# A change to a kernel

A Trainium2 kernel in Tile for eight cores. Each change is traced through the code before it is run; then its result is given, and at the end why.

## The inputs

From the reference program:

~~~python
kernel_name = 'mk_sandwich_d1_jaxref_r2_9a5a61'
~~~

The reference program's inputs, by name, type and shape, before any split over the cores:

~~~text
L0_attn_x: bfloat16 [2, 4096, 512]
L0_attn_w_qkv: bfloat16 [1536, 512]
L0_attn_w_proj: bfloat16 [512, 512]
L0_attn_b_proj: bfloat16 [512]
L0_ffn_Wq: bfloat16 [512, 512]
L0_ffn_Wk: bfloat16 [512, 512]
L0_ffn_Wv: bfloat16 [512, 512]
L0_ffn_Wqa: bfloat16 [512, 64]
L0_ffn_Wqb: bfloat16 [64, 512]
L0_ffn_Wka: bfloat16 [512, 64]
L0_ffn_Wkb: bfloat16 [64, 512]
L0_ffn_Wg1a: bfloat16 [512, 16]
L0_ffn_Wg1b: bfloat16 [16, 512]
L0_ffn_bg1: bfloat16 [512]
L0_ffn_Wg2a: bfloat16 [512, 16]
L0_ffn_Wg2b: bfloat16 [16, 512]
L0_ffn_bg2: bfloat16 [512]
L0_ffn_We: bfloat16 [512, 4]
L0_ffn_Wga: bfloat16 [512, 64]
L0_ffn_Wgb: bfloat16 [64, 512]
L0_ffn_norm_w: bfloat16 [64]
L0_ffn_Wo: bfloat16 [512, 512]
~~~

## The kernel

This version passes the check below. Parts that the changes do not touch are left out, as marked.

~~~python
from concourse import mybir, bass
import concourse.tile as tile
F = mybir.ActivationFunctionType
A = mybir.AluOpType
X = mybir.AxisListType
f32 = mybir.dt.float32
bf = mybir.dt.bfloat16
NCH = 8
P = 128
D = 512
GROUPS = [list(range(8))]
LN_EPS = 1e-5
ATT_EPS = 1.1920928955078125e-07
P_ATT = "L0_attn_"
P_FFN = "L0_ffn_"
def input_shard_spec():
    return {"L0_attn_x": ("core_a", ("core_b", "hbm"), None)}
def kernel(tc, ins, outs):
    nc = tc.nc
    v, s, g, pe, sy = nc.vector, nc.scalar, nc.gpsimd, nc.tensor, nc.sync
    out = outs[0]
    pid = nc.vector.partition_id()
    def order(prev, cur):
        if prev is not None:
            tc.add_manual_dep(
                cur.ins,
                prev.ins.name,
                mybir.DependencyInfo(mybir.DependencyClass.NoSync, mybir.DependencyReason.DATA),
                reason="psum group order",
            )
        return cur
    with tc.sbuf_pool(name="const", bufs=1) as cp, \
# ... lines 33 to 35 left out
        def mm(shape=(P, 512), dt=f32):
            return pm.tile(list(shape), dt, tag="mm", name="mm")
        def pipe(fn, n, lag=1):
            live, i, step = [], 0, 0
            while live or i < n:
                if i < n and step % lag == 0:
                    live.append(fn(i))
                    i += 1
                step += 1
                keep = []
                for t in live:
                    try:
                        next(t)
                        keep.append(t)
                    except StopIteration:
                        pass
                live = keep
        early = tc.sbuf_pool(name="early", bufs=1)
        er = early.__enter__()
        xs = cp.tile([P, NCH, D], bf, name="xs")
        xv = ins["L0_attn_x"][0].rearrange("(c p) d -> p c d", p=P)
        wraw = er.tile([P, 16, D], bf, name="wraw")
        wqkv = ins["L0_attn_w_qkv"].rearrange("(o p) d -> p o d", p=P)
        def xload(i):
            sy.dma_start(out=xs[:, 2 * i:2 * i + 2, :], in_=xv[:, 2 * i:2 * i + 2, :])
        xload(0)
        sy.dma_start(out=wraw[:, 4:8, :], in_=wqkv[:, 4:8, :])
        sy.dma_start(out=wraw[:, 8:12, :], in_=wqkv[:, 8:12, :])
        for i in range(1, 4):
            xload(i)
        sy.dma_start(out=wraw[:, 0:4, :], in_=wqkv[:, 0:4, :])
        sy.dma_start(out=wraw[:, 12:16, :], in_=ins["L0_attn_w_proj"].rearrange("(o p) d -> p o d", p=P))
        def wload(name):
            t = cp.tile([P, 4, D], bf, name="w_" + name)
            sy.dma_start(out=t[:], in_=ins[P_FFN + name].rearrange("(k p) d -> p k d", p=P))
            return t
        wsm = cp.tile([P, 4, 260], bf, name="wsm")
        g.memset(wsm[:], 0.0)
        with nc.allow_non_contiguous_dma(reason="small weights"):
            for nm, c0, w in (("Wqa", 0, 64), ("Wka", 64, 64), ("Wga", 128, 64), ("Wg1a", 192, 16), ("Wg2a", 224, 16), ("We", 256, 4)):
                sy.dma_start(out=wsm[:, :, c0:c0 + w], in_=ins[P_FFN + nm].rearrange("(k p) d -> p k d", p=P))
        wb = cp.tile([P, 5, D], bf, name="wb")
        g.memset(wb[:], 0.0)
        wbq, wbk, wbg, wbz1, wbz2 = [wb[:, i, :] for i in range(5)]
        sy.dma_start(out=wb[0:64, 0, :], in_=ins[P_FFN + "Wqb"][:])
        sy.dma_start(out=wb[64:128, 1, :], in_=ins[P_FFN + "Wkb"][:])
        sy.dma_start(out=wb[0:64, 2, :], in_=ins[P_FFN + "Wgb"][:])
        sy.dma_start(out=wb[64:80, 3, :], in_=ins[P_FFN + "Wg1b"][:])
        sy.dma_start(out=wb[80:81, 3, :], in_=ins[P_FFN + "bg1"][:].unsqueeze(0))
        sy.dma_start(out=wb[96:112, 4, :], in_=ins[P_FFN + "Wg2b"][:])
        sy.dma_start(out=wb[112:113, 4, :], in_=ins[P_FFN + "bg2"][:].unsqueeze(0))
        bpc = cp.tile([P, 4], bf, name="bpc")
        with nc.allow_non_contiguous_dma(reason="bias column"):
            sy.dma_start(out=bpc[:], in_=ins["L0_attn_b_proj"].rearrange("(k p) -> p k", p=P))
        bpr = cp.tile([1, D], bf, name="bpr")
        sy.dma_start(out=bpr[:], in_=ins["L0_attn_b_proj"][:].unsqueeze(0))
        nw = cp.tile([P, 1], bf, name="nw")
        sy.dma_start(out=nw[0:64, :], in_=ins[P_FFN + "norm_w"][:].unsqueeze(1))
        sy.dma_start(out=nw[64:128, :], in_=ins[P_FFN + "norm_w"][:].unsqueeze(1))
        wq = wload("Wq")
        wo = wload("Wo")
        ident = cp.tile([P, P], bf, name="ident")
        lmask = cp.tile([P, P], bf, name="lmask")
        tm = cp.tile([P, P], bf, name="tm")
# ... lines 100 to 109 left out
        indh = cp.tile([P, 2], bf, name="indh")
# ... lines 111 to 113 left out
        bmask = cp.tile([P, 4], bf, name="bmask")
# ... lines 115 to 117 left out
        sel = cp.tile([4, 4, P], bf, name="sel")
        g.memset(sel[:], 1.0)
        g.affine_select(sel[:], sel[:], pattern=[[1, 4], [0, P]], compare_op=A.is_equal, fill=0.0, base=0, channel_multiplier=-1)
        ones1 = cp.tile([1, P], bf, name="ones1")
        g.memset(ones1[:], 1.0)
        onesb = cp.tile([P, P], bf, name="onesb")
        v.memset(onesb[:], 1.0)
        selrow = cp.tile([P, P], bf, name="selrow")
# ... lines 126 to 128 left out
        eps = cp.tile([P, 1], f32, name="eps")
        v.memset(eps[:], LN_EPS)
        hpow = cp.tile([P, 16], f32, name="hpow")
        v.memset(hpow[:, 0:8], -0.5)
        v.memset(hpow[:, 8:16], 0.5)
        mtab = cp.tile([P, 8, 4], f32, name="mtab")
# ... lines 135 to 138 left out
        mk = cp.tile([P, 4], f32, name="mk")
        v.tensor_copy(mk[:], mtab[:].rearrange("p a b -> p (a b)")[:, bass.ds(pid * 4, 4)])
        def rsqrt(dst, var, n, scale=1.0, inv=None, pool=True):
            t = wp.tile([P, 8], f32, tag="rs_t", name="rs_t")
            if pool:
                g.tensor_scalar(t[:, 0:n], var, float(scale), LN_EPS, op0=A.mult, op1=A.add)
                g.tensor_tensor(dst, t[:, 0:n], hpow[:, 0:n], op=A.pow)
                if inv is not None:
                    g.tensor_tensor(inv, t[:, 0:n], hpow[:, 8:8 + n], op=A.pow)
                return
            act(t[:, 0:n], var, F.Ln, bias=eps[:], scale=float(scale))
            act(dst, t[:, 0:n], F.Exp, scale=-0.5)
        def ln_stats(src, rs, pool=True):
            st = wp.tile([P, 6], f32, tag="ln_st", name="ln_st")
            mv = wp.tile([P, 2], f32, tag="ln_mv", name="ln_mv")
            v.bn_stats(st[:], src)
            v.bn_aggr(mv[:], st[:])
            rsqrt(rs, mv[:, 1:2], 1, pool=pool)
            return mv
        jk = er.tile([P, 4, D], bf, name="jk")
        wmean = er.tile([P, 12], f32, name="wmean")
        def centre(blk):
            for o in range(4):
                r = blk * 4 + o
                if o < 3:
                    v.tensor_scalar(jk[:, o, :], wraw[:, r, :], 1.0 / D, 0.0, op0=A.mult, op1=A.add, accum_out=wmean[:, r:r + 1])
                else:
                    s.activation(jk[:, o, :], wraw[:, r, :], F.Copy, scale=1.0 / D, accum_out=wmean[:, r:r + 1])
            for o in range(4):
                r = blk * 4 + o
                v.tensor_scalar(wraw[:, r, :], wraw[:, r, :], wmean[:, r:r + 1], None, op0=A.subtract)
        wT = er.tile([P, 4, 2048], bf, name="wT")
        cnt = [0]
        def evac(o_, i_):
            cnt[0] += 1
            if cnt[0] % 2:
                s.copy(o_, i_)
            else:
                v.tensor_copy(o_, i_)
        def wtrans(blk):
            for i in range(4):
                pt = mm((P, 512), bf)
                for o in range(4):
                    pe.transpose(pt[:, o * P:(o + 1) * P], wraw[:, blk * 4 + o, i * P:(i + 1) * P], ident[:])
                evac(wT[:, i, blk * 512:(blk + 1) * 512], pt[:])
        def transpose4(dst, src):
            pt = mm((P, 4, P), bf)
            for i in range(4):
                pe.transpose(pt[:, i, :], src[:, i * P:(i + 1) * P], ident[:])
            s.copy(dst, pt[:])
        xT = cp.tile([P, 4, NCH * P], bf, name="xT")
        cx0 = pa.tile([P, 2, 256], f32, tag="acc0", name="cx0")
        cx1 = pa.tile([P, 2, 256], f32, tag="acc1", name="cx1")
        cx = [cx0, cx1]
        vx_t = []
        for i in range(4):
            vx = er.tile([P, 4, 129], bf, name=f"vx{i}")
# ... lines 196 to 203 left out
        lgA = cp.tile([P, NCH, 4], f32, name="lgA")
        sdA = cp.tile([P, NCH], f32, name="sdA")
        def l1a(c):
            ts = slice(c * P, (c + 1) * P)
            if c > 1:
                transpose4(xT[:, :, ts], xs[:, c, :])
            st = wp.tile([P, 6], f32, tag="ln_st", name="ln_st")
            mv = wp.tile([P, 2], f32, tag="ln_mv", name="ln_mv")
            rs = wp.tile([P, 1], f32, tag="ln_rs", name="ln_rs")
            v.bn_stats(st[:], xs[:, c, :])
            v.bn_aggr(mv[:], st[:])
            rsqrt(rs[:], mv[:, 1:2], 1, inv=sdA[:, c:c + 1])
            yield
            kp = mm()
            for i in range(4):
                pe.matmul(kp[:], lhsT=xT[:, i, ts], rhs=wT[:, i, 512:1024], start=i == 0, stop=i == 3)
            kk = er.tile([P, D], bf, tag="kk", name="kk", bufs=4)
# ... lines 221 to 231 left out
            for gi in range(4):
                m = pe.matmul(cx[gi // 2][:, gi % 2, 0:129], lhsT=kk[:, gi * P:(gi + 1) * P], rhs=vx[:, gi, :],
                              start=(c == 0 and gi % 2 == 0), stop=(c == NCH - 1), skip_group_check=True)
                prev[gi // 2] = order(prev[gi // 2], m)
            yield
        pipe(l1a, NCH, 1)
        centre(0)
        wtrans(0)
        wtrans(3)
        csend = cp.tile([P, 4, 33], bf, name="csend")
        for b in range(2):
            for q in range(4):
                v.tensor_copy(csend[32 * q:32 * q + 32, 2 * b:2 * b + 2, 0:32], cx[b][32 * q:32 * q + 32, :, 32 * q:32 * q + 32])
            v.tensor_copy(csend[:, 2 * b:2 * b + 2, 32:33], cx[b][:, :, 128:129])
        call = er.tile([P, 8, 132], bf, name="call")
        with tc.collective(replica_groups=GROUPS, shared_outs=[call[:]], sems=1) as cc:
            (recv,) = cc.sems
            inc = cc.remote_dma_broadcast_einops(call[:], csend[:].rearrange("p a b -> p (a b)"), remote_sem=recv, repeat="R p f -> S p R f")
            cc.wait_inc(recv, inc, acquire=[call[:]])
        qT = er.tile([P, 4, NCH * P], bf, name="qT")
        for h in range(2):
            ts = slice(h * 512, (h + 1) * 512)
            for gi in range(4):
                qp = mm()
                for i in range(4):
                    pe.matmul(qp[:], lhsT=wT[:, i, gi * P:(gi + 1) * P], rhs=xT[:, i, ts], start=i == 0, stop=i == 3)
                s.activation(qT[:, gi, ts], qp[:], F.Relu)
        v.tensor_scalar(wq[:], wq[:], 0.125, None, op0=A.mult)
        v.tensor_scalar(wbq, wbq, 0.125, None, op0=A.mult)
        v.tensor_scalar(sdA[:], sdA[:], ATT_EPS, None, op0=A.mult)
        w2p = mm((P, 7, 4))
        for cb in range(4):
            for ob_ in range(4):
                pe.matmul(w2p[:, cb, :], lhsT=wraw[:, 12 + ob_, cb * P:(cb + 1) * P], rhs=wsm[:, ob_, 256:260], start=ob_ == 0, stop=ob_ == 3)
        for i in range(4):
            pe.matmul(w2p[:, 4, :], lhsT=onesb[:], rhs=wsm[:, i, 256:260], start=i == 0, stop=i == 3)
        for i in range(4):
            pe.matmul(w2p[0:1, 5, :], lhsT=bpc[:, i:i + 1], rhs=wsm[:, i, 256:260], start=i == 0, stop=i == 3)
        w2f = cp.tile([P, 4, 4], f32, name="w2f")
        w2 = cp.tile([P, 4, 8], bf, name="w2")
# ... lines 272 to 274 left out
        swe = cp.tile([P, 4], f32, name="swe")
        v.tensor_copy(swe[:], w2p[:, 4, :])
        bwf = cp.tile([1, 4], f32, name="bwf")
        bw = cp.tile([1, 8], bf, name="bw")
        v.tensor_copy(bwf[:], w2p[0:1, 5, :])
        v.tensor_copy(bw[:, 0:4], bwf[:])
        v.tensor_tensor(bw[:, 4:8], bwf[:], bw[:, 0:4], op=A.subtract)
        v.tensor_scalar(wo[:], wo[:], nw[:], None, op0=A.mult)
        csum = cp.tile([P, 132], f32, name="csum")
        half = (pid // 4) * (4 * 132)
        v.tensor_reduce(out=csum[:], in_=call[:].rearrange("p r f -> p (r f)")[:, bass.ds(half, 528)].rearrange("p (r f) -> p f r", r=4), op=A.add, axis=X.X)
        bd = cp.tile([P, 4, 4, 33], bf, name="bd")
        for gi in range(4):
            v.tensor_tensor(bd[:, gi], csum[:].rearrange("p (a b) -> p a b", a=4)[:, gi:gi + 1, :].to_broadcast([P, 4, 33]),
                            bmask[:].unsqueeze(2).to_broadcast([P, 4, 33]), op=A.mult)
        x1 = xs
        x3T = xT
        abs_ = cp.tile([P, 2, NCH * P], bf, name="abs")
        lgB = cp.tile([P, NCH, 8], f32, name="lgB")
        rs2 = cp.tile([P, NCH], f32, name="rs2")
        rs3 = cp.tile([P, NCH], f32, name="rs3")
        nbm = cp.tile([P, NCH], f32, name="nbm")
        sp1, sp2, tabl = [], [], []
        pre = None
        def act(*a_, **k_):
            return order(pre, s.activation(*a_, **k_))
        def resid_ln(pool, dst, yp, res, rs, onpool=True):
            mv = ln_stats(yp[:], rs, onpool)
            nb = wp.tile([P, 1], f32, tag="nb", name="nb")
            v.tensor_scalar(nb[:], mv[:, 0:1], rs, -1.0, op0=A.mult, op1=A.mult)
            yn = pool.tile([P, D], bf, tag="yn", name="yn", bufs=2)
            s.activation(yn[:], yp[:], F.Identity, bias=nb[:], scale=rs)
            g.tensor_tensor(dst, yn[:], res, op=A.add)
            return nb
        def l1b(c):
            ts = slice(c * P, (c + 1) * P)
            at = er.tile([P, D], bf, tag="at", name="at", bufs=4)
            for b in range(2):
                op = mm((P, 8, 33))
                for j in range(2):
                    gi = 2 * b + j
                    pe.matmul(op[:, 4 * j:4 * j + 4, :], lhsT=qT[:, gi, ts], rhs=bd[:, gi].rearrange("p a b -> p (a b)"), start=True, stop=True)
                z = wp.tile([P, 8], f32, tag="z", name="z")
                v.tensor_scalar(z[:], op[:, :, 32], sdA[:, c:c + 1], None, op0=A.add)
                v.reciprocal(z[:], z[:])
                v.tensor_tensor(at[:, b * 256:(b + 1) * 256].rearrange("p (a b) -> p a b", a=8), op[:, :, 0:32],
                                z[:].unsqueeze(2).to_broadcast([P, 8, 32]), op=A.mult)
            yield
            aT = er.tile([P, 4, P], bf, tag="aT", name="aT", bufs=6)
            transpose4(aT[:], at)
            yield
            yp = pa.tile([P, 512], f32, tag=f"acc{c % 2}", name="yp")
            pe.matmul(yp[:], lhsT=ones1[:], rhs=bpr[:], start=True, stop=False)
            for i in range(4):
                pe.matmul(yp[:], lhsT=aT[:, i, :], rhs=wT[:, i, 1536:2048], start=False, stop=i == 3)
            nb = resid_ln(er, x1[:, c, :], yp, xs[:, c, :], rs2[:, c:c + 1])
            yield
            mv = ln_stats(x1[:, c, :], rs3[:, c:c + 1])
            v.tensor_tensor(nbm[:, c:c + 1], nb[:], mv[:, 0:1], op=A.subtract)
            xn = er.tile([P, D], bf, tag="kk", name="xn", bufs=4)
            v.tensor_scalar(xn[:], x1[:, c, :], mv[:, 0:1], rs3[:, c:c + 1], op0=A.subtract, op1=A.mult)
            yield
            transpose4(x3T[:, :, ts], xn)
            yield
            lp = mm((P, 264))
            pv = order(None, pe.matmul(lp[:, 256:264], lhsT=ones1[:], rhs=bw[:], start=True, stop=False, skip_group_check=True))
            for i in range(4):
                pv = order(pv, pe.matmul(lp[:, 256:264], lhsT=aT[:, i, :], rhs=w2[:, i, :], start=False, stop=i == 3, skip_group_check=True))
            for m_ in range(2):
                for i in range(4):
                    pv = order(pv, pe.matmul(lp[:, m_ * P:(m_ + 1) * P], lhsT=wsm[:, i, m_ * P:(m_ + 1) * P], rhs=x3T[:, i, ts], start=False, stop=(i == 3 and m_ == 0), skip_group_check=True))
            pv = order(pv, pe.matmul(lp[:, P:2 * P], lhsT=selrow[:], rhs=onesb[:], start=False, stop=True, skip_group_check=True))
            s.copy(abs_[:, :, ts], lp[:, 0:256].rearrange("p (a b) -> p a b", a=2))
            v.tensor_copy(lgB[:, c, :], lp[:, 256:264])
            yield
            for (lst, w_, nm) in ((sp1, wbz1, "sp1"), (sp2, wbz2, "sp2")):
                zp = mm()
                pe.matmul(zp[:], lhsT=abs_[:, 1, ts], rhs=w_, start=True, stop=True)
                spt = cp.tile([P, D], bf, name=f"{nm}_{c}")
                tabl.append(s.activation(spt[:], zp[:], F.Softplus, scale=-1.0))
                lst.append(spt)
            yield
# ... lines 357 to 361 left out
        dp = late.__enter__()
        f1 = tc.sbuf_pool(name="f1", bufs=1, reuse_waits="tile")
        fp = f1.__enter__()
        wk = fp.tile([P, 4, D], bf, name="wk")
        wv = fp.tile([P, 4, D], bf, name="wv")
        sy.dma_start(out=wk[:], in_=ins[P_FFN + "Wk"].rearrange("(k p) d -> p k d", p=P))
        sy.dma_start(out=wv[:], in_=ins[P_FFN + "Wv"].rearrange("(k p) d -> p k d", p=P))
# ... lines 369 to 371 left out
        lg = cp.tile([P, NCH, 4], f32, name="lg")
# ... lines 373 to 375 left out
        lt_ = cp.tile([P, NCH, 4], f32, name="lt_")
# ... lines 377 to 379 left out
        lmx = cp.tile([P, NCH], f32, name="lmx")
        v.tensor_reduce(out=lmx[:], in_=lg[:], op=A.max, axis=X.X)
        oh = cp.tile([P, NCH, 4], f32, name="oh")
        v.tensor_tensor(oh[:], lg[:], lmx[:].unsqueeze(2).to_broadcast([P, NCH, 4]), op=A.is_equal)
        ld = cp.tile([P, NCH, 4], f32, name="ld")
        v.tensor_tensor(ld[:], lg[:], lmx[:].unsqueeze(2).to_broadcast([P, NCH, 4]), op=A.subtract)
        act(ld[:], ld[:], F.Exp)
        rw = cp.tile([P, NCH], f32, name="rw")
        v.tensor_reduce(out=rw[:], in_=ld[:], op=A.add, axis=X.X)
        v.reciprocal(rw[:], rw[:])
        ohb = cp.tile([P, NCH, 4], bf, name="ohb")
        v.tensor_copy(ohb[:], oh[:])
        rwoh = cp.tile([P, NCH, 4], bf, name="rwoh")
        v.tensor_tensor(rwoh[:], oh[:], rw[:].unsqueeze(2).to_broadcast([P, NCH, 4]), op=A.mult)
        ohh = cp.tile([P, NCH, 4, 2], bf, name="ohh")
        for h in range(2):
            v.tensor_scalar(ohh[:, :, :, h], oh[:], indh[:, h:h + 1], None, op0=A.mult)
        H = cp.tile([P, 20, 17], f32, name="H")
        v.memset(H[:, :, 16:17], 0.0)
        dd = cp.tile([P, 20, NCH], f32, name="dd")
        tme, m2, oTs = [], [], []
        S = dp.tile([P, NCH - 1, 1280], bf, name="S")
        send = dp.tile([P, 1300], bf, name="send")
        kg1T, kg2T, vs, last_exp = [], [], [], [None]
        def ph1(c):
            ts = slice(c * P, (c + 1) * P)
            kp = mm()
            for i in range(4):
                pe.matmul(kp[:], lhsT=x3T[:, i, ts], rhs=wk[:, i, :], start=i == 0, stop=i == 3)
            gm = mm()
            pe.matmul(gm[:], lhsT=tm[:], rhs=sp1[c][:], start=True, stop=True)
            eg = fp.tile([P, D], bf, tag="eg1", name="eg1", bufs=3)
            act(eg[:], gm[:], F.Exp, scale=-1.0)
            kg1 = fp.tile([P, D], bf, tag="kg1", name="kg1", bufs=3)
            v.tensor_tensor(kg1[:], kp[:], eg[:], op=A.mult)
            yield
            tp = mm((4, 2, P), bf)
            pe.transpose(tp[:, 0, :], ohb[:, c, :], ident[:])
            pe.transpose(tp[:, 1, :], rwoh[:, c, :], ident[:])
            oT = dp.tile([4, 2, P], bf, name=f"oT{c}")
# ... lines 420 to 428 left out
            t = dp.tile([P, P], bf, tag="tme", name="tme", bufs=8)
            v.tensor_tensor(t[:], Ep[:, 0, :], tm[:], op=A.mult)
            tme.append(t)
            t = dp.tile([P, P], bf, tag="m2", name="m2", bufs=8)
            v.tensor_tensor(t[:], Ep[:, 1, :], lmask[:], op=A.mult)
            m2.append(t)
            yield
            lp = mm((P, 8, 64))
            pe.matmul(lp[:], lhsT=abT[:, ts], rhs=wbk, start=True, stop=True)
            mx = wp.tile([P, 8], f32, tag="mx", name="mx")
            v.tensor_reduce(out=mx[:], in_=lp[:], op=A.max, axis=X.X)
            ls = fp.tile([P, 8, 64], f32, tag="ls", name="ls", bufs=3)
            v.tensor_tensor(ls[:], lp[:], mx[:].unsqueeze(2).to_broadcast([P, 8, 64]), op=A.subtract)
            e1 = fp.tile([P, 8, 64], bf, tag="e1", name="e1", bufs=3)
            act(e1[:], ls[:], F.Exp)
            sm = wp.tile([P, 8], f32, tag="sm", name="sm")
            v.tensor_reduce(out=sm[:], in_=e1[:], op=A.add, axis=X.X)
            v.reciprocal(sm[:], sm[:])
            v.tensor_scalar(sm[:], sm[:], rw[:, c:c + 1], None, op0=A.mult)
# ... lines 448 to 450 left out
            eg = fp.tile([P, D], bf, tag="eg2", name="eg2", bufs=3)
            last_exp[0] = act(eg[:], gm[:], F.Exp, scale=-1.0)
            kg2u = fp.tile([P, 8, 64], bf, tag="kg2u", name="kg2u", bufs=3)
            v.tensor_tensor(kg2u[:], e1[:], eg[:].rearrange("p (a b) -> p a b", a=8), op=A.mult)
            kg2 = fp.tile([P, D], bf, tag="kg2", name="kg2", bufs=3)
            g.tensor_tensor(kg2[:].rearrange("p (a b) -> p a b", a=8), kg2u[:], sm[:].unsqueeze(2).to_broadcast([P, 8, 64]), op=A.mult)
            yield
            t = dp.tile([P, 4, P], bf, tag="kg1T", name="kg1T", bufs=8)
# ... lines 459 to 461 left out
            for i in range(4):
                pe.matmul(vp[:], lhsT=x3T[:, i, ts], rhs=wv[:, i, :], start=i == 0, stop=i == 3)
            vt = dp.tile([P, D], bf, tag="vt", name="vt", bufs=8)
            s.copy(vt[:], vp[:])
            vs.append(vt)
            vm = fp.tile([P, 8, 4, 64], bf, tag="vm", name="vm", bufs=3)
            for e in range(4):
                v.tensor_scalar(vm[:, :, e, :], vt[:].rearrange("p (a b) -> p a b", a=8), oh[:, c, e:e + 1], None, op0=A.mult)
            yield
            t = dp.tile([P, 4, P], bf, tag="kg2T", name="kg2T", bufs=8)
            transpose4(t[:], kg2)
            kg2T.append(t)
            w0 = pa.tile([P, 512], f32, tag="acc0", name="w0")
            w1 = pa.tile([P, 512], f32, tag="acc1", name="w1")
# ... lines 476 to 497 left out
        cum = cp.tile([P, 16, 20], f32, name="cum")
        v.tensor_reduce(out=cum[:, 15, :], in_=H[:], op=A.add, axis=X.X)
        act(send[:, 1280:1300], cum[:, 15, :], F.Exp)
        f1.__exit__(None, None, None)
        f2 = tc.sbuf_pool(name="f2", bufs=1, reuse_waits="tile")
        fp = f2.__enter__()
        sall = nc.dram_tensor("sall", [8 * P, 1300], bf)
        with tc.collective(replica_groups=GROUPS, shared_outs=[sall[:]], sems=1) as cc:
            (recv,) = cc.sems
            inc = cc.remote_dma_broadcast_einops(sall[:], send[:], remote_sem=recv, repeat="R p f -> S (R p) f")
            cc.wait_inc(recv, inc, acquire=[sall[:]])
        sg, tabl2 = [], []
        for c in range(NCH):
            ts = slice(c * P, (c + 1) * P)
            gp = mm()
            pe.matmul(gp[:], lhsT=smT[:, ts], rhs=wbg, start=True, stop=True)
            t = dp.tile([P, D], bf, tag="sg", name="sg", bufs=8)
            tabl2.append(order(last_exp[0], s.activation(t[:], gp[:], F.Silu)))
# ... lines 516 to 521 left out
        for i in range(1, 15):
            v.tensor_tensor(cum[:, i, :], cum[:, i - 1, :], H[:, :, i], op=A.add)
        pex = cp.tile([P, 15, 20], f32, name="pex")
        act(pex[:], cum[:, 0:15, :], F.Exp)
        spre = []
        spid = sy.partition_id()
        for i in range(3):
            spre.append(fp.tile([P, 1300], bf, tag="ev", name="spre", bufs=4))
            sy.dma_start(out=spre[i][:], in_=sall[bass.ds((spid // 4) * (4 * P) + i * P, P), :])
        Sin = dp.tile([P, 20, 64], f32, name="Sin")
        tS = fp.tile([P, 20, 64], bf, tag="Sp", name="tS", bufs=1)
        dS = cp.tile([P, 20], f32, name="dS")
        def slot(i, a, b):
            return spre[i][:, a:b]
        v.tensor_scalar(Sin[:].rearrange("p a b -> p (a b)"), slot(0, 0, 1280), mk[:, 0:1], None, op0=A.mult)
        for i in (1, 2):
            v.tensor_scalar(dS[:], slot(i, 1280, 1300), -1.0, mk[:, i:i + 1], op0=A.add, op1=A.mult)
            v.tensor_scalar(dS[:], dS[:], 1.0, None, op0=A.add)
            v.tensor_tensor(tS[:], Sin[:], dS[:].unsqueeze(2).to_broadcast([P, 20, 64]), op=A.mult)
            v.scalar_tensor_tensor(Sin[:].rearrange("p a b -> p (a b)"), in0=slot(i, 0, 1280), scalar=mk[:, i:i + 1],
                                   in1=tS[:].rearrange("p a b -> p (a b)"), op0=A.mult, op1=A.add)
        def ph2(c):
            ts = slice(c * P, (c + 1) * P)
            qg = []
            for k, (spt, tmm) in enumerate(((sp1[c], tm), (sp2[c], tme[c]))):
                gT = mm((P, 4, P))
                for pr in range(4):
                    pe.matmul(gT[:, pr, :], lhsT=spt[:, pr * P:(pr + 1) * P], rhs=tmm[:], start=True, stop=True)
                eT = fp.tile([P, 4, P], bf, tag=f"eT{k}", name="eT", bufs=2)
# ... lines 551 to 559 left out
                t = fp.tile([P, 4, P], bf, tag=f"qg{k}", name="qg", bufs=2)
# ... lines 561 to 566 left out
            mkb = fp.tile([P, 4, P], bf, tag="mkb", name="mkb", bufs=2)
            s.copy(mkb[:], Mp[:])
            qm = fp.tile([P, 4, 4, P], bf, tag="qm", name="qm", bufs=2)
# ... lines 570 to 572 left out
            for k, (kT, q_, msk) in enumerate(((kg1T[c], qg[0], lmask), (kg2T[c], qg[1], m2[c]))):
                aps = [mm((P, 4, P)), mm((P, 4, P))]
                for pr in range(4):
                    for par in range(2):
                        o = 64 * par
                        pe.matmul(aps[par][:, pr, :], lhsT=kT[o:o + 64, pr, :], rhs=q_[o:o + 64, pr, :], start=True, stop=True, tile_position=(o, 0))
                for par in range(2):
                    t = fp.tile([P, 4, P], bf, tag=f"am{k}{par}", name="am", bufs=2)
                    v.tensor_tensor(t[:], aps[par][:], msk[:].unsqueeze(1).to_broadcast([P, 4, P]), op=A.mult)
                    am[k][par] = t
            St = fp.tile([P, 20, 64], bf, tag="St", name="St", bufs=2)
            Sp = fp.tile([P, 20, 64], bf, tag="Sp", name="Sp", bufs=1) if c else St
            g.tensor_tensor(Sp[:], Sin[:], pex[:, 2 * c, :].unsqueeze(2).to_broadcast([P, 20, 64]), op=A.mult)
            if c:
                v.tensor_tensor(St[:].rearrange("p a b -> p (a b)"), Sp[:].rearrange("p a b -> p (a b)"), S[:, c - 1, :], op=A.add)
            yield
            ob = fp.tile([P, 4, 2, 64], bf, tag="ob", name="ob", bufs=2)
            ss = wp.tile([P, 4, 2], f32, tag="ss", name="ss")
            if c % 2:
                ops_ = [mm((P, 4, 64)), mm((P, 4, 64))]
            else:
                ops_ = [pa.tile([P, 4, 64], f32, tag=f"acc{par}", name="op") for par in range(2)]
            pv = None
            for pr in range(4):
                for e in range(5):
                    for par in range(2):
                        o = 64 * par
                        lt = qg[0][o:o + 64, pr, :] if e == 4 else qm[o:o + 64, e, pr, :]
                        rt = St[o:o + 64, 16 + pr, :] if e == 4 else St[o:o + 64, pr * 4 + e, :]
                        pv = order(pv, pe.matmul(ops_[par][:, pr, :], lhsT=lt, rhs=rt, start=(pr == 0 and e == 0), stop=False, tile_position=(o, 0), skip_group_check=True))
            for pr in range(4):
                for par in range(2):
                    h = 2 * pr + par
                    for k in range(2):
                        pv = order(pv, pe.matmul(ops_[par][:, pr, :], lhsT=am[k][par][:, pr, :], rhs=vs[c][:, h * 64:h * 64 + 64], start=False, stop=(pr == 3 and k == 1), skip_group_check=True))
            yield
            for par in range(2):
                sq = fp.tile([P, 4, 64], bf, tag="sq", name="sq", bufs=2)
                act(sq[:], ops_[par][:], F.Square)
                v.tensor_reduce(out=ss[:, :, par], in_=sq[:], op=A.add, axis=X.X)
            rr = wp.tile([P, 8], f32, tag="rr", name="rr")
            rsqrt(rr[:], ss[:].rearrange("p a b -> p (a b)"), 8, scale=1.0 / 64, pool=False)
            gs = fp.tile([P, 4, 2, 64], bf, tag="gs", name="gs", bufs=2)
            v.tensor_tensor(gs[:].rearrange("p a b d -> p (a b) d"), sg[c][:].rearrange("p (a d) -> p a d", a=8), rr[:].unsqueeze(2).to_broadcast([P, 8, 64]), op=A.mult)
            for par in range(2):
                v.tensor_tensor(ob[:, :, par, :], ops_[par][:], gs[:, :, par, :], op=A.mult)
            yield
            oTt = fp.tile([P, 4, P], bf, tag="aT", name="oTt", bufs=2)
            transpose4(oTt[:], ob[:].rearrange("p a b d -> p (a b d)"))
            yield
            yp = mm()
            for i in range(4):
                pe.matmul(yp[:], lhsT=oTt[:, i, :], rhs=wo[:, i, :], start=i == 0, stop=i == 3)
            rsF = wp.tile([P, 1], f32, tag="ln_rs", name="rsF")
            resid_ln(fp, xs[:, c, :], yp, x1[:, c, :], rsF[:], onpool=False)
            yield
        pipe(ph2, NCH, 1)
        of = out.rearrange("b t d -> (b t) d").rearrange("(r c p) d -> c p r d", r=8, c=NCH, p=P)
        for js in ((0, 1, 2, 3), (4, 5), (6, 7)):
            ev = {j: fp.tile([P, 8, D], bf, tag="ev", name="ev", bufs=4) for j in js}
            with tc.collective(replica_groups=GROUPS, shared_outs=[ev[j][:] for j in js], sems=len(js)) as cc:
                incs = []
                for k, j in enumerate(js):
                    incs.append(cc.remote_dma_broadcast_einops(ev[j][:], xs[:, j, :], remote_sem=cc.sems[k], repeat="R p f -> S p R f"))
                for k, j in enumerate(js):
                    cc.wait_inc(cc.sems[k], incs[k], acquire=[ev[j][:]])
            for j in js:
                sy.dma_start(out=of[j], in_=ev[j][:])
        f2.__exit__(None, None, None)
        late.__exit__(None, None, None)
~~~

## The check

Each version is built for the chip and then run in the instruction-level simulator with its race detector on. The run must end, and the outputs must be finite and agree with the reference within bounds. A version can fail by a data race, a semaphore race, a deadlock, NaN or inf, wrong values, a read of memory that it has not written, or a refusal by the build. The simulator fills memory that was never written with NaN and refuses most reads of bytes that still belong to an earlier tile. Tile gives a tile its slot at its first write; tiles of one tag take their slots in the order in which the code first writes them, while other ready work may be reordered; a deadlock over slots is found when the kernel is built. The race detector takes semaphore waits and drains, with what follows from them, as order. Queue order serves between TensorE's matmuls and transposes, except in the row-tile case below; on another engine it does not order a compute instruction's write after an earlier compute instruction's read, whatever the distance. It also counts as data races, when nothing orders them, two engines on one PSUM bank and 32-partition quadrant, reads included; two matmuls from different row tiles of one tiling mode into one bank and quadrant; and two Pool instructions in which different Q7 cores both read or both write the same 16 partitions, the cores being counted from each operand's start partition. A wait on an engine's compute instruction covers its earlier compute instructions. Most reads of SBUF or PSUM bytes last written under another tensor's name are refused, padding included.

## Change 1, to the kernel above

~~~diff
--- before.py
+++ after.py
@@ -70,12 +70,12 @@
             sy.dma_start(out=t[:], in_=ins[P_FFN + name].rearrange("(k p) d -> p k d", p=P))
             return t
         wsm = cp.tile([P, 4, 260], bf, name="wsm")
-        g.memset(wsm[:], 0.0)
+        v.memset(wsm[:], 0.0)
         with nc.allow_non_contiguous_dma(reason="small weights"):
             for nm, c0, w in (("Wqa", 0, 64), ("Wka", 64, 64), ("Wga", 128, 64), ("Wg1a", 192, 16), ("Wg2a", 224, 16), ("We", 256, 4)):
                 sy.dma_start(out=wsm[:, :, c0:c0 + w], in_=ins[P_FFN + nm].rearrange("(k p) d -> p k d", p=P))
         wb = cp.tile([P, 5, D], bf, name="wb")
-        g.memset(wb[:], 0.0)
+        v.memset(wb[:], 0.0)
         wbq, wbk, wbg, wbz1, wbz2 = [wb[:, i, :] for i in range(5)]
         sy.dma_start(out=wb[0:64, 0, :], in_=ins[P_FFN + "Wqb"][:])
         sy.dma_start(out=wb[64:128, 1, :], in_=ins[P_FFN + "Wkb"][:])
@@ -139,7 +139,7 @@
         mk = cp.tile([P, 4], f32, name="mk")
         v.tensor_copy(mk[:], mtab[:].rearrange("p a b -> p (a b)")[:, bass.ds(pid * 4, 4)])
         def rsqrt(dst, var, n, scale=1.0, inv=None, pool=True):
-            t = wp.tile([P, 8], f32, tag="rs_t", name="rs_t")
+            t = wp.tile([P, 8], f32, tag="rs_t", name="rs_t", bufs=8)
             if pool:
                 g.tensor_scalar(t[:, 0:n], var, float(scale), LN_EPS, op0=A.mult, op1=A.add)
                 g.tensor_tensor(dst, t[:, 0:n], hpow[:, 0:n], op=A.pow)
@@ -149,8 +149,8 @@
             act(t[:, 0:n], var, F.Ln, bias=eps[:], scale=float(scale))
             act(dst, t[:, 0:n], F.Exp, scale=-0.5)
         def ln_stats(src, rs, pool=True):
-            st = wp.tile([P, 6], f32, tag="ln_st", name="ln_st")
-            mv = wp.tile([P, 2], f32, tag="ln_mv", name="ln_mv")
+            st = wp.tile([P, 6], f32, tag="ln_st", name="ln_st", bufs=8)
+            mv = wp.tile([P, 2], f32, tag="ln_mv", name="ln_mv", bufs=8)
             v.bn_stats(st[:], src)
             v.bn_aggr(mv[:], st[:])
             rsqrt(rs, mv[:, 1:2], 1, pool=pool)
@@ -207,8 +207,8 @@
             ts = slice(c * P, (c + 1) * P)
             if c > 1:
                 transpose4(xT[:, :, ts], xs[:, c, :])
-            st = wp.tile([P, 6], f32, tag="ln_st", name="ln_st")
-            mv = wp.tile([P, 2], f32, tag="ln_mv", name="ln_mv")
+            st = wp.tile([P, 6], f32, tag="ln_st", name="ln_st", bufs=8)
+            mv = wp.tile([P, 2], f32, tag="ln_mv", name="ln_mv", bufs=8)
             rs = wp.tile([P, 1], f32, tag="ln_rs", name="ln_rs")
             v.bn_stats(st[:], xs[:, c, :])
             v.bn_aggr(mv[:], st[:])
@@ -235,30 +235,6 @@
                 prev[gi // 2] = order(prev[gi // 2], m)
             yield
         pipe(l1a, NCH, 1)
-        centre(0)
-        wtrans(0)
-        wtrans(3)
-        csend = cp.tile([P, 4, 33], bf, name="csend")
-        for b in range(2):
-            for q in range(4):
-                v.tensor_copy(csend[32 * q:32 * q + 32, 2 * b:2 * b + 2, 0:32], cx[b][32 * q:32 * q + 32, :, 32 * q:32 * q + 32])
-            v.tensor_copy(csend[:, 2 * b:2 * b + 2, 32:33], cx[b][:, :, 128:129])
-        call = er.tile([P, 8, 132], bf, name="call")
-        with tc.collective(replica_groups=GROUPS, shared_outs=[call[:]], sems=1) as cc:
-            (recv,) = cc.sems
-            inc = cc.remote_dma_broadcast_einops(call[:], csend[:].rearrange("p a b -> p (a b)"), remote_sem=recv, repeat="R p f -> S p R f")
-            cc.wait_inc(recv, inc, acquire=[call[:]])
-        qT = er.tile([P, 4, NCH * P], bf, name="qT")
-        for h in range(2):
-            ts = slice(h * 512, (h + 1) * 512)
-            for gi in range(4):
-                qp = mm()
-                for i in range(4):
-                    pe.matmul(qp[:], lhsT=wT[:, i, gi * P:(gi + 1) * P], rhs=xT[:, i, ts], start=i == 0, stop=i == 3)
-                s.activation(qT[:, gi, ts], qp[:], F.Relu)
-        v.tensor_scalar(wq[:], wq[:], 0.125, None, op0=A.mult)
-        v.tensor_scalar(wbq, wbq, 0.125, None, op0=A.mult)
-        v.tensor_scalar(sdA[:], sdA[:], ATT_EPS, None, op0=A.mult)
         w2p = mm((P, 7, 4))
         for cb in range(4):
             for ob_ in range(4):
@@ -279,14 +255,39 @@
         v.tensor_copy(bwf[:], w2p[0:1, 5, :])
         v.tensor_copy(bw[:, 0:4], bwf[:])
         v.tensor_tensor(bw[:, 4:8], bwf[:], bw[:, 0:4], op=A.subtract)
+        centre(0)
+        wtrans(0)
+        csend = cp.tile([P, 4, 33], bf, name="csend")
+        for b in range(2):
+            for q in range(4):
+                v.tensor_copy(csend[32 * q:32 * q + 32, 2 * b:2 * b + 2, 0:32], cx[b][32 * q:32 * q + 32, :, 32 * q:32 * q + 32])
+            v.tensor_copy(csend[:, 2 * b:2 * b + 2, 32:33], cx[b][:, :, 128:129])
+        call = er.tile([P, 8, 132], bf, name="call")
+        with tc.collective(replica_groups=GROUPS, shared_outs=[call[:]], sems=1) as cc:
+            (recv,) = cc.sems
+            inc = cc.remote_dma_broadcast_einops(call[:], csend[:].rearrange("p a b -> p (a b)"), remote_sem=recv, repeat="R p f -> S p R f")
+            cc.wait_inc(recv, inc, acquire=[call[:]])
+        qT = er.tile([P, 4, NCH * P], bf, name="qT")
+        for h in range(2):
+            ts = slice(h * 512, (h + 1) * 512)
+            for gi in range(4):
+                qp = mm()
+                for i in range(4):
+                    pe.matmul(qp[:], lhsT=wT[:, i, gi * P:(gi + 1) * P], rhs=xT[:, i, ts], start=i == 0, stop=i == 3)
+                s.activation(qT[:, gi, ts], qp[:], F.Relu)
+        wtrans(3)
+        v.tensor_scalar(wq[:], wq[:], 0.125, None, op0=A.mult)
+        v.tensor_scalar(wbq, wbq, 0.125, None, op0=A.mult)
+        v.tensor_scalar(sdA[:], sdA[:], ATT_EPS, None, op0=A.mult)
         v.tensor_scalar(wo[:], wo[:], nw[:], None, op0=A.mult)
-        csum = cp.tile([P, 132], f32, name="csum")
-        half = (pid // 4) * (4 * 132)
-        v.tensor_reduce(out=csum[:], in_=call[:].rearrange("p r f -> p (r f)")[:, bass.ds(half, 528)].rearrange("p (r f) -> p f r", r=4), op=A.add, axis=X.X)
-        bd = cp.tile([P, 4, 4, 33], bf, name="bd")
-        for gi in range(4):
-            v.tensor_tensor(bd[:, gi], csum[:].rearrange("p (a b) -> p a b", a=4)[:, gi:gi + 1, :].to_broadcast([P, 4, 33]),
-                            bmask[:].unsqueeze(2).to_broadcast([P, 4, 33]), op=A.mult)
+        with tc.high_priority():
+            csum = cp.tile([P, 132], f32, name="csum")
+            half = (pid // 4) * (4 * 132)
+            v.tensor_reduce(out=csum[:], in_=call[:].rearrange("p r f -> p (r f)")[:, bass.ds(half, 528)].rearrange("p (r f) -> p f r", r=4), op=A.add, axis=X.X)
+            bd = cp.tile([P, 4, 4, 33], bf, name="bd")
+            for gi in range(4):
+                v.tensor_tensor(bd[:, gi], csum[:].rearrange("p (a b) -> p a b", a=4)[:, gi:gi + 1, :].to_broadcast([P, 4, 33]),
+                                bmask[:].unsqueeze(2).to_broadcast([P, 4, 33]), op=A.mult)
         x1 = xs
         x3T = xT
         abs_ = cp.tile([P, 2, NCH * P], bf, name="abs")
@@ -300,12 +301,13 @@
             return order(pre, s.activation(*a_, **k_))
         def resid_ln(pool, dst, yp, res, rs, onpool=True):
             mv = ln_stats(yp[:], rs, onpool)
-            nb = wp.tile([P, 1], f32, tag="nb", name="nb")
+            yield None
+            nb = wp.tile([P, 1], f32, tag="nb", name="nb", bufs=8)
             v.tensor_scalar(nb[:], mv[:, 0:1], rs, -1.0, op0=A.mult, op1=A.mult)
             yn = pool.tile([P, D], bf, tag="yn", name="yn", bufs=2)
             s.activation(yn[:], yp[:], F.Identity, bias=nb[:], scale=rs)
-            g.tensor_tensor(dst, yn[:], res, op=A.add)
-            return nb
+            v.tensor_tensor(dst, yn[:], res, op=A.add)
+            yield nb
         def l1b(c):
             ts = slice(c * P, (c + 1) * P)
             at = er.tile([P, D], bf, tag="at", name="at", bufs=4)
@@ -320,14 +322,17 @@
                 v.tensor_tensor(at[:, b * 256:(b + 1) * 256].rearrange("p (a b) -> p a b", a=8), op[:, :, 0:32],
                                 z[:].unsqueeze(2).to_broadcast([P, 8, 32]), op=A.mult)
             yield
-            aT = er.tile([P, 4, P], bf, tag="aT", name="aT", bufs=6)
+            aT = er.tile([P, 4, P], bf, tag="aT", name="aT", bufs=8)
             transpose4(aT[:], at)
             yield
             yp = pa.tile([P, 512], f32, tag=f"acc{c % 2}", name="yp")
             pe.matmul(yp[:], lhsT=ones1[:], rhs=bpr[:], start=True, stop=False)
             for i in range(4):
                 pe.matmul(yp[:], lhsT=aT[:, i, :], rhs=wT[:, i, 1536:2048], start=False, stop=i == 3)
-            nb = resid_ln(er, x1[:, c, :], yp, xs[:, c, :], rs2[:, c:c + 1])
+            st_ = resid_ln(er, x1[:, c, :], yp, xs[:, c, :], rs2[:, c:c + 1])
+            next(st_)
+            yield
+            nb = next(st_)
             yield
             mv = ln_stats(x1[:, c, :], rs3[:, c:c + 1])
             v.tensor_tensor(nbm[:, c:c + 1], nb[:], mv[:, 0:1], op=A.subtract)
@@ -399,7 +404,7 @@
         dd = cp.tile([P, 20, NCH], f32, name="dd")
         tme, m2, oTs = [], [], []
         S = dp.tile([P, NCH - 1, 1280], bf, name="S")
-        send = dp.tile([P, 1300], bf, name="send")
+        send = cp.tile([P, 1300], bf, name="send")
         kg1T, kg2T, vs, last_exp = [], [], [], [None]
         def ph1(c):
             ts = slice(c * P, (c + 1) * P)
@@ -410,7 +415,7 @@
             pe.matmul(gm[:], lhsT=tm[:], rhs=sp1[c][:], start=True, stop=True)
             eg = fp.tile([P, D], bf, tag="eg1", name="eg1", bufs=3)
             act(eg[:], gm[:], F.Exp, scale=-1.0)
-            kg1 = fp.tile([P, D], bf, tag="kg1", name="kg1", bufs=3)
+            kg1 = fp.tile([P, D], bf, tag="kg1", name="kg1", bufs=4)
             v.tensor_tensor(kg1[:], kp[:], eg[:], op=A.mult)
             yield
             tp = mm((4, 2, P), bf)
@@ -438,7 +443,9 @@
             mx = wp.tile([P, 8], f32, tag="mx", name="mx")
             v.tensor_reduce(out=mx[:], in_=lp[:], op=A.max, axis=X.X)
             ls = fp.tile([P, 8, 64], f32, tag="ls", name="ls", bufs=3)
-            v.tensor_tensor(ls[:], lp[:], mx[:].unsqueeze(2).to_broadcast([P, 8, 64]), op=A.subtract)
+            s.copy(ls[:], lp[:])
+            g.tensor_tensor(ls[:], ls[:], mx[:].unsqueeze(2).to_broadcast([P, 8, 64]), op=A.subtract)
+            yield
             e1 = fp.tile([P, 8, 64], bf, tag="e1", name="e1", bufs=3)
             act(e1[:], ls[:], F.Exp)
             sm = wp.tile([P, 8], f32, tag="sm", name="sm")
@@ -465,8 +472,11 @@
             s.copy(vt[:], vp[:])
             vs.append(vt)
             vm = fp.tile([P, 8, 4, 64], bf, tag="vm", name="vm", bufs=3)
-            for e in range(4):
-                v.tensor_scalar(vm[:, :, e, :], vt[:].rearrange("p (a b) -> p a b", a=8), oh[:, c, e:e + 1], None, op0=A.mult)
+            v8 = vt[:].rearrange("p (a b) -> p a b", a=8)
+            for e in range(2):
+                v.tensor_scalar(vm[:, :, e, :], v8, oh[:, c, e:e + 1], None, op0=A.mult)
+            act(vm[:, :, 2, :], v8, F.Copy, scale=oh[:, c, 2:3])
+            g.tensor_tensor(vm[:, :, 3, :], v8, ohb[:, c, 3:4].unsqueeze(2).to_broadcast([P, 8, 64]), op=A.mult)
             yield
             t = dp.tile([P, 4, P], bf, tag="kg2T", name="kg2T", bufs=8)
             transpose4(t[:], kg2)
@@ -501,11 +511,12 @@
         f1.__exit__(None, None, None)
         f2 = tc.sbuf_pool(name="f2", bufs=1, reuse_waits="tile")
         fp = f2.__enter__()
-        sall = nc.dram_tensor("sall", [8 * P, 1300], bf)
-        with tc.collective(replica_groups=GROUPS, shared_outs=[sall[:]], sems=1) as cc:
+        evb = fp.tile([P, 4 * 8 * D], bf, name="evb")
+        sall = evb[:, 0:8 * 1300]
+        with tc.collective(replica_groups=GROUPS, shared_outs=[sall], sems=1) as cc:
             (recv,) = cc.sems
-            inc = cc.remote_dma_broadcast_einops(sall[:], send[:], remote_sem=recv, repeat="R p f -> S (R p) f")
-            cc.wait_inc(recv, inc, acquire=[sall[:]])
+            inc = cc.remote_dma_broadcast_einops(sall.rearrange("p (r f) -> p r f", r=8), send[:], remote_sem=recv, repeat="R p f -> S p R f")
+            cc.wait_inc(recv, inc, acquire=[sall])
         sg, tabl2 = [], []
         for c in range(NCH):
             ts = slice(c * P, (c + 1) * P)
@@ -523,23 +534,26 @@
             v.tensor_tensor(cum[:, i, :], cum[:, i - 1, :], H[:, :, i], op=A.add)
         pex = cp.tile([P, 15, 20], f32, name="pex")
         act(pex[:], cum[:, 0:15, :], F.Exp)
-        spre = []
-        spid = sy.partition_id()
-        for i in range(3):
-            spre.append(fp.tile([P, 1300], bf, tag="ev", name="spre", bufs=4))
-            sy.dma_start(out=spre[i][:], in_=sall[bass.ds((spid // 4) * (4 * P) + i * P, P), :])
-        Sin = dp.tile([P, 20, 64], f32, name="Sin")
-        tS = fp.tile([P, 20, 64], bf, tag="Sp", name="tS", bufs=1)
-        dS = cp.tile([P, 20], f32, name="dS")
-        def slot(i, a, b):
-            return spre[i][:, a:b]
-        v.tensor_scalar(Sin[:].rearrange("p a b -> p (a b)"), slot(0, 0, 1280), mk[:, 0:1], None, op0=A.mult)
-        for i in (1, 2):
-            v.tensor_scalar(dS[:], slot(i, 1280, 1300), -1.0, mk[:, i:i + 1], op0=A.add, op1=A.mult)
-            v.tensor_scalar(dS[:], dS[:], 1.0, None, op0=A.add)
-            v.tensor_tensor(tS[:], Sin[:], dS[:].unsqueeze(2).to_broadcast([P, 20, 64]), op=A.mult)
-            v.scalar_tensor_tensor(Sin[:].rearrange("p a b -> p (a b)"), in0=slot(i, 0, 1280), scalar=mk[:, i:i + 1],
-                                   in1=tS[:].rearrange("p a b -> p (a b)"), op0=A.mult, op1=A.add)
+        Sin = dp.tile([P, 20, 64], bf, name="Sin")
+        pidg = nc.gpsimd.partition_id()
+        with tc.high_priority():
+            dS = cp.tile([P, 2, 20], f32, name="dS")
+            wgt = cp.tile([P, 20], f32, name="wgt")
+            uS = [fp.tile([P, 20, 64], bf, tag="St", name="uS", bufs=2) for _ in range(2)]
+            sb = (pid // 4) * (4 * 1300)
+            sbg = (pidg // 4) * (4 * 1300)
+            for i in (1, 2):
+                d = dS[:, i - 1, :]
+                v.tensor_scalar(d, sall[:, bass.ds(sb + (i * 1300 + 1280), 20)], -1.0, mk[:, i:i + 1], op0=A.add, op1=A.mult)
+                v.tensor_scalar(d, d, 1.0, None, op0=A.add)
+            v.tensor_tensor(wgt[:], dS[:, 0, :], dS[:, 1, :], op=A.mult)
+            v.tensor_scalar(wgt[:], wgt[:], mk[:, 0:1], None, op0=A.mult)
+            v.tensor_scalar(dS[:, 1, :], dS[:, 1, :], mk[:, 1:2], None, op0=A.mult)
+            g.tensor_tensor(uS[0][:], sall[:, bass.ds(sbg + 1300, 1280)].rearrange("p (a b) -> p a b", b=64), dS[:, 1, :].unsqueeze(2).to_broadcast([P, 20, 64]), op=A.mult)
+            v.tensor_tensor(uS[1][:], sall[:, bass.ds(sb, 1280)].rearrange("p (a b) -> p a b", b=64), wgt[:].unsqueeze(2).to_broadcast([P, 20, 64]), op=A.mult)
+            v.scalar_tensor_tensor(Sin[:].rearrange("p a b -> p (a b)"), in0=sall[:, bass.ds(sb + 2600, 1280)], scalar=mk[:, 2:3],
+                                   in1=uS[1][:].rearrange("p a b -> p (a b)"), op0=A.mult, op1=A.add)
+            v.tensor_tensor(Sin[:], Sin[:], uS[0][:], op=A.add)
         def ph2(c):
             ts = slice(c * P, (c + 1) * P)
             qg = []
@@ -578,7 +592,11 @@
                         pe.matmul(aps[par][:, pr, :], lhsT=kT[o:o + 64, pr, :], rhs=q_[o:o + 64, pr, :], start=True, stop=True, tile_position=(o, 0))
                 for par in range(2):
                     t = fp.tile([P, 4, P], bf, tag=f"am{k}{par}", name="am", bufs=2)
-                    v.tensor_tensor(t[:], aps[par][:], msk[:].unsqueeze(1).to_broadcast([P, 4, P]), op=A.mult)
+                    src_ = aps[par]
+                    if k == 0:
+                        src_ = fp.tile([P, 4, P], bf, tag="amx", name="amx", bufs=2)
+                        s.copy(src_[:], aps[par][:])
+                    v.tensor_tensor(t[:], src_[:], msk[:].unsqueeze(1).to_broadcast([P, 4, P]), op=A.mult)
                     am[k][par] = t
             St = fp.tile([P, 20, 64], bf, tag="St", name="St", bufs=2)
             Sp = fp.tile([P, 20, 64], bf, tag="Sp", name="Sp", bufs=1) if c else St
@@ -586,12 +604,8 @@
             if c:
                 v.tensor_tensor(St[:].rearrange("p a b -> p (a b)"), Sp[:].rearrange("p a b -> p (a b)"), S[:, c - 1, :], op=A.add)
             yield
-            ob = fp.tile([P, 4, 2, 64], bf, tag="ob", name="ob", bufs=2)
-            ss = wp.tile([P, 4, 2], f32, tag="ss", name="ss")
-            if c % 2:
-                ops_ = [mm((P, 4, 64)), mm((P, 4, 64))]
-            else:
-                ops_ = [pa.tile([P, 4, 64], f32, tag=f"acc{par}", name="op") for par in range(2)]
+            ss = wp.tile([P, 8], f32, tag="ss", name="ss")
+            ops_ = [pa.tile([P, 4, 64], f32, tag=f"acc{par}", name="op") for par in range(2)]
             pv = None
             for pr in range(4):
                 for e in range(5):
@@ -605,38 +619,44 @@
                     h = 2 * pr + par
                     for k in range(2):
                         pv = order(pv, pe.matmul(ops_[par][:, pr, :], lhsT=am[k][par][:, pr, :], rhs=vs[c][:, h * 64:h * 64 + 64], start=False, stop=(pr == 3 and k == 1), skip_group_check=True))
-            yield
+            os_ = fp.tile([P, 4, 2, 64], bf, tag="os", name="os", bufs=2)
             for par in range(2):
-                sq = fp.tile([P, 4, 64], bf, tag="sq", name="sq", bufs=2)
-                act(sq[:], ops_[par][:], F.Square)
-                v.tensor_reduce(out=ss[:, :, par], in_=sq[:], op=A.add, axis=X.X)
+                s.copy(os_[:, :, par, :], ops_[par][:])
+            yield
+            o8 = os_[:].rearrange("p a b d -> p (a b) d")
+            sq = fp.tile([P, 8, 64], bf, tag="sq", name="sq", bufs=1)
+            act(sq[:], o8, F.Square)
+            v.tensor_reduce(out=ss[:], in_=sq[:], op=A.add, axis=X.X)
             rr = wp.tile([P, 8], f32, tag="rr", name="rr")
-            rsqrt(rr[:], ss[:].rearrange("p a b -> p (a b)"), 8, scale=1.0 / 64, pool=False)
-            gs = fp.tile([P, 4, 2, 64], bf, tag="gs", name="gs", bufs=2)
-            v.tensor_tensor(gs[:].rearrange("p a b d -> p (a b) d"), sg[c][:].rearrange("p (a d) -> p a d", a=8), rr[:].unsqueeze(2).to_broadcast([P, 8, 64]), op=A.mult)
-            for par in range(2):
-                v.tensor_tensor(ob[:, :, par, :], ops_[par][:], gs[:, :, par, :], op=A.mult)
+            rsqrt(rr[:], ss[:], 8, scale=1.0 / 64, pool=False)
+            ob = fp.tile([P, 8, 64], bf, tag="ob", name="ob", bufs=2)
+            v.tensor_tensor(ob[:], o8, sg[c][:].rearrange("p (a d) -> p a d", a=8), op=A.mult)
+            g.tensor_tensor(ob[:], ob[:], rr[:].unsqueeze(2).to_broadcast([P, 8, 64]), op=A.mult)
             yield
             oTt = fp.tile([P, 4, P], bf, tag="aT", name="oTt", bufs=2)
-            transpose4(oTt[:], ob[:].rearrange("p a b d -> p (a b d)"))
+            transpose4(oTt[:], ob[:].rearrange("p a d -> p (a d)"))
             yield
             yp = mm()
             for i in range(4):
                 pe.matmul(yp[:], lhsT=oTt[:, i, :], rhs=wo[:, i, :], start=i == 0, stop=i == 3)
-            rsF = wp.tile([P, 1], f32, tag="ln_rs", name="rsF")
-            resid_ln(fp, xs[:, c, :], yp, x1[:, c, :], rsF[:], onpool=False)
+            rsF = wp.tile([P, 1], f32, tag="rsF", name="rsF")
+            st_ = resid_ln(fp, xs[:, c, :], yp, x1[:, c, :], rsF[:], onpool=False)
+            next(st_)
+            yield
+            next(st_)
             yield
         pipe(ph2, NCH, 1)
         of = out.rearrange("b t d -> (b t) d").rearrange("(r c p) d -> c p r d", r=8, c=NCH, p=P)
-        for js in ((0, 1, 2, 3), (4, 5), (6, 7)):
-            ev = {j: fp.tile([P, 8, D], bf, tag="ev", name="ev", bufs=4) for j in js}
-            with tc.collective(replica_groups=GROUPS, shared_outs=[ev[j][:] for j in js], sems=len(js)) as cc:
+        evs = [evb[:, i * 8 * D:(i + 1) * 8 * D] for i in range(4)]
+        for js, st_ in (((0, 1), "a"), ((2, 3), "b"), ((4, 5), "a"), ((6, 7), "b")):
+            ev = {j: evs[j % 4] for j in js}
+            with tc.collective(replica_groups=GROUPS, shared_outs=[ev[j] for j in js], sems=len(js), stream=st_) as cc:
                 incs = []
                 for k, j in enumerate(js):
-                    incs.append(cc.remote_dma_broadcast_einops(ev[j][:], xs[:, j, :], remote_sem=cc.sems[k], repeat="R p f -> S p R f"))
+                    incs.append(cc.remote_dma_broadcast_einops(ev[j].rearrange("p (r f) -> p r f", r=8), xs[:, j, :], remote_sem=cc.sems[k], repeat="R p f -> S p R f"))
                 for k, j in enumerate(js):
-                    cc.wait_inc(cc.sems[k], incs[k], acquire=[ev[j][:]])
+                    cc.wait_inc(cc.sems[k], incs[k], acquire=[ev[j]])
             for j in js:
-                sy.dma_start(out=of[j], in_=ev[j][:])
+                sy.dma_start(out=of[j], in_=ev[j].rearrange("p (r f) -> p r f", r=8))
         f2.__exit__(None, None, None)
         late.__exit__(None, None, None)
~~~

### Trace

1. Hunks in order.
 - The `wsm` and `wb` memsets move from Pool to DVE.
 - `rs_t`, `ln_st`, `ln_mv` get `bufs=8` (tiny tiles in `wp`).
 - The `w2p` block moves ahead of `centre(0)`; `wtrans(3)` moves after the `qT` loop.
 - `csum`/`bd` are wrapped in `tc.high_priority()`.
 - `resid_ln` becomes a generator, `nb` gets 8 slots, and its last add moves to DVE.
 - `l1b` gains a stage, and `aT` goes from 6 to 8 slots.
 - `send` moves from `dp` to `cp`.
 - `ph1`: `kg1` goes from 3 to 4 slots, `ls` is made by ACT then Pool, one `yield` is added, and `vm` is split over DVE, ACT and Pool.
 - `sall` turns from DRAM into a slice of the new SBUF tile `evb`; the `Sin` recurrence is rewritten with `uS` in tag `St`.
 - `ph2`: new `amx` and `os`, `ops_` always in `acc0`/`acc1`, `ob` by DVE and Pool, split residual.
 - Final gather: four collectives of two chunks on streams "a" and "b", in slices of `evb`.

2. Does any moved block read something not yet made? The `w2p` matmuls read `wraw[:, 12 + ob_, ...]`, `wsm`, `onesb` and `bpc`, all loaded or set far above. `centre` is called in print with block 0 only, and it writes `wraw` rows 0 to 3, not 12 to 15. `wtrans(3)` fills `wT[..., 1536:2048]`, first read by `yp` in `l1b`, still later. `wtrans(0)` precedes `qT`. Lines 272 to 274, which make `w2`, are left out. The printed lines supply every input that the `w2p` matmuls name.

3. `resid_ln` as a generator. First `next(st_)` runs `ln_stats` and stops at `yield None`; the second makes `nb`, `yn` and the add, and returns `nb`. In `l1b` this gives `nb = next(st_)` the tile, not None. In `ph2` both halves run before the final `yield`. Neither caller drops the second half, so `x1[:, c, :]` and the final `xs[:, c, :]` are written.

4. Slots in the longer `l1b`. Stages: 0 `at`, 1 `aT`, 2 `yp`, 3 `nb`, 4 `xn`, 5 transpose, 6 `lp`, 7 softplus. `aT` of chunk 0 is written at step 1 and last read at step 6. `pipe` runs the oldest chunk first, so at step 6 chunk 5 writes the sixth `aT` after chunk 0's read: 8 slots suffice. `yp` of chunk 0 holds `acc0` from step 2 to 3; chunk 2 asks for it at step 4. `mv` and `nb` cross one stage each with 8 slots. No tile here waits on a later one.

5. `ph1` with its extra stage: does `kg1` deadlock? The `kg1` transpose follows the fifth yield; a state use in the left-out lines 476 to 497 would be stage 6. Taking stage 6, chunk 4's `kg1` at step 4 wants chunk 0's slot, freed at step 6. That write waits while holding `kp[4]` in `mm`; chunk 0's stage 6 needs `kg2`, made at step 4, and a later `mm` slot, not `kg1[4]`. Other ready work may pass the waiting write. So it is a delay with no cycle, provided `mm` has another slot beside those of `kp[4]` and `kp[5]`. Tag `mm` is already needed twice at once by `aps`, so it has at least two; a third is not shown in the print. `kg2` is made in stage 4 and used in stage 6, and `ls` crosses one stage with 3 slots.

6. Operands in `ph1`. `s.copy(ls[:], lp[:])` reads PSUM on ACT; the Pool subtract reads only `ls` and `mx`, both SBUF, so the rule that GpSimd has no PSUM access holds. `lp` is also read by the DVE max; Tile serializes two engines on one bank. `vm` quarters 0 and 1 come from DVE, 2 from ACT with a `[P, 1]` scale `oh[:, c, 2:3]`, 3 from Pool with `ohb`; the Trainium skill's ScalarE page allows a per-partition pointer scale. All four values of `e` are written once. One-hot values are exact in bf16. The in-place Pool operations start at partition 0 and keep each core on its own 16 partitions.

7. `send` and `evb`. `send` lives in `cp` under one name, and `send[:, 1280:1300]` is still written before the collective. `evb` has 4·8·512 = 16384 elements, 32768 bytes, the same as the four old `ev` slots of 8192 bytes. `sall` is 10400 elements; its view is `[128, 8, 1300]`, matching `"R p f -> S p R f"`, the pattern `call` used with `[128, 8, 132]`. Could a peer write `evb` while this core still uses those bytes for `f1` tiles? `shared_outs=[sall]` declares the region to the collective as `shared_outs=[call[:]]` did, and `evb` takes its slot at that first write, after the `f1` releases.

8. Dynamic reads of `sall`. `sb` is 0 or 5200. The largest read is 5200 + 2600 + 1300 = 9100, under 10400, and the wait acquired the whole slice. Pool uses its own `pidg`, DVE uses `pid`. All starts are even bytes, fit for bf16.

9. Is the new `Sin` the same function? Old: s0·mk0, then times d1 plus s1·mk1, then times d2 plus s2·mk2. New: `wgt` = d1·d2·mk0 is taken before `dS[:, 1, :]` is overwritten with d2·mk1. Then `uS[0]` = s1·d2·mk1, `uS[1]` = s0·wgt, and the sum adds s2·mk2. The terms agree. `Sin` is now bf16, but it is consumed by a product rounded to bf16 in `Sp`, so the added error is of the same size as one already present.

10. Tag `St`: `uS[0]`, `uS[1]`, then `St` of chunk 0. Both `uS` are read only by the three `Sin` operations, which need no `St`. Chunk 0's `St` needs `Sin`, which follows anyway. The first two slots free themselves.

11. `ph2` PSUM. `ops_` of every chunk use `acc0` and `acc1`; of the 64-row matmuls, `par` 0 writes one bank from row tile 0, `par` 1 the other from row tile 64, so two row tiles of one tiling mode never share a bank. The copies into `os_` are in the same stage, so chunk c+1's first matmuls wait only on those. `os_` `[P, 4, 2, 64]` flattened gives head 2·pr + par, as `ss` had. `yp` in `mm` is held over one stage, but its reader depends only on statistics of that same `yp`.

12. `ph2` arithmetic: `ob` = o·silu, then times `rr` on Pool, all SBUF. `amx` is filled by ACT before its DVE read, only for `k == 0`; for `k == 1` `src_` stays `aps[par]`. `rsF` has its own tag, so `ln_rs` keeps one size and use.

13. Space in the late phase: `Sin` −2560, `gs` −2048, `amx` +2048, `os` +2048; `send` merely changes pool. Net is near zero. Early growth is `aT` 2048 plus `send` 2600 and small tiles; the total cannot be formed, and growth is small.

14. Final gather. (0,1) covers `evb` 0 to 8191 and (2,3) covers 8192 to 16383. Both overlap `sall`, whose readers are recorded on the same tile, so the ready signal must follow them. (4,5) reuses the slices of (0,1) after the `of[0]`, `of[1]` DMAs read them; likewise (6,7). Is a semaphore shared between overlapping collectives? Each has its own two `cc.sems`, and the two in flight carry different stream names. How `stream` orders its signals is not visible; a semaphore or ordering fault there remains possible but is not shown.

15. Weighing: no step reached a failure. The riskiest new access is the peers' write of chunks 0 to 2 over `sall` bytes; `shared_outs=[ev[j] for j in js]` on the one tile `evb` closes it. The `kg1` shortage is next, closed by step 5 if `mm` has a third slot. The forecast is a pass, with residual doubt over the stream argument and the left-out lines.

Verdict before the run: it passes the check (chance of passing: 76 in 100).

### Result

The version passed the check.

## Why change 1 passed

A near version deadlocked:

~~~text
concourse.bass_interp.DeadlockException: Deadlock detected!
Core 0, ins I-2295, BassTilePoolBoundary (release boundary of pool f1) from kernel.py::511 deadlocked waiting for instruction I-2302, InstRemoteDMABroadcastHostgenTriggerAnt from kernel.py::518 to complete in instruction I-2295
Core 0, ins I-2295, BassTilePoolBoundary (release boundary of pool f1) from kernel.py::511 deadlocked waiting for instruction I-4234, BassTileRelease from test.py::544 to start in instruction I-2295
[cut]
~~~

From that version to this one:

~~~diff
--- before.py
+++ after.py
@@ -405,5 +405,5 @@
         tme, m2, oTs = [], [], []
         S = dp.tile([P, NCH - 1, 1280], bf, name="S")
-        send = fp.tile([P, 1300], bf, name="send")
+        send = cp.tile([P, 1300], bf, name="send")
         kg1T, kg2T, vs, last_exp = [], [], [], [None]
         def ph1(c):
~~~

The place most easily broken is the second gather's source. `f1.__exit__(None, None, None)` comes before the broadcast that reads `send[:]`, and `evb`, the destination, is now allocated in `f2`, the pool opened right after.

In the near version `send` was a tile of `fp`, at that point pool f1. The broadcast is then a reader of an f1 tile issued after f1's exit. The message shows it: the "release boundary of pool f1" (I-2295) waits for I-2302, the `InstRemoteDMABroadcastHostgenTriggerAnt` of the broadcast, and for I-4234, a `BassTileRelease`. The boundary must see f1's tiles finished. A broadcast with `repeat=` is a push: each core writes into the `evb` of every receiver. Likely the cycle closes because the broadcast stands behind the boundary, through the f2 tile `evb` that reuses f1's space; the message prints only the boundary's side.

The passing line is `send = cp.tile([P, 1300], bf, name="send")`. Pool `cp` is not closed at that boundary, so the broadcast is no f1 accessor and the boundary needs nothing issued after it. The kernel before the change was protected likewise: `send` came from `dp`, the `late` pool, which exits at the very end.

That a pool's boundary waits for its tiles' accessors comes from the message, together with the Tile rule that a release depends on all accessors.

On a chip. No chip run of this version is shown, and a pass in the simulator leaves that open.

The trace in hindsight. The forecast was right, but the deciding risk was barely tested. Step 7 says "`send` lives in `cp` under one name" and never asks why the pool matters against `f1.__exit__`; its remark that `evb` takes its slot "after the `f1` releases" held the other half. Step 15 ranks the peers' write over `sall` and `kg1` as the main risks instead.

Step 4 holds on a recount: with the added stage the statistics are in stage 2, the residual in 3, `xn` in 4, the transpose in 5 and `lp` in 6, so `aT` of chunk 0 is last read at step 6.

Step 10 miscounts in "the three `Sin` operations": two operations read the `uS` tiles, the `scalar_tensor_tensor` (`uS[1]`) and the last add (`uS[0]`). Its conclusion stands.

Step 5 rested partly on left-out lines. The pass settles the `stream` doubt for the simulator.

To carry over. When a tile is read by an instruction written after its pool's exit, such as a broadcast placed behind `f1.__exit__`, check that the tile comes from a pool still open there, above all when the next pool's tile is that instruction's destination.
